# A change to a kernel

A Trainium2 kernel in raw Bass. Each change is traced through the code before it is run; then its result is given, and at the end why.

## The inputs

From the reference program:

~~~python
kernel_name = 'mk_metaformer_d1_conv_nhwc512_r4_fe1062'
_drawn_inputs = setup_inputs
def setup_inputs(seed: int=0):
    np.random.seed(seed)
    _w = jnp.asarray
    def _rec_inputs():
        import jax
        import jax.numpy as jnp
        _gk = jax.random.key(seed)
        x = -0.000125 + 0.9999 * jax.random.normal(jax.random.fold_in(_gk, 1), (16, 16, 16, 128), jnp.float32)
        return x
    x = _rec_inputs()
    def _L0_conv_setup():
        import jax, jax.numpy as jnp
        import numpy as np
        B, H, W, C = (16, 16, 16, 128)
        DIM, VDIM = (64, 64)
        key = jax.random.key(seed)
        ks = jax.random.split(key, 5)
        s = 0.02
        return {'x': jax.random.normal(ks[0], (B, H, W, C), jnp.float32), 'Wq': jax.random.normal(ks[1], (C, DIM), jnp.float32) * s, 'bq': jnp.zeros((DIM,), jnp.float32), 'Wk': jax.random.normal(ks[2], (C, VDIM), jnp.float32) * s, 'bk': jnp.zeros((VDIM,), jnp.float32), 'Wv': jax.random.normal(ks[3], (C, VDIM), jnp.float32) * s, 'bv': jnp.zeros((VDIM,), jnp.float32), 'Wr': jax.random.normal(ks[4], (DIM, C), jnp.float32) * s, 'br': jnp.zeros((C,), jnp.float32)}
    _L0_conv_all = _L0_conv_setup()
    _L0_conv_in = {k: v for k, v in _L0_conv_all.items() if k in ('Wq', 'bq', 'Wk', 'bk', 'Wv', 'bv', 'Wr', 'br')}
    del _L0_conv_all
    def _L0_ffn_setup():
        import jax, jax.numpy as jnp
        import numpy as np
        NUM_EXPERTS = 8
        TOP_K = 2
        key = jax.random.key(seed)
        ks = jax.random.split(key, 6)
        B, S, D, F, E = (2, 512, 128, 384, NUM_EXPERTS)
        scale = 0.02
        return {'x': jax.random.normal(ks[0], (B, S, D), dtype=jnp.float32), 'Wg': jax.random.normal(ks[1], (D, E), dtype=jnp.float32) * scale, 'W1': jax.random.normal(ks[2], (E, D, F), dtype=jnp.float32) * scale, 'W2': jax.random.normal(ks[3], (E, F, D), dtype=jnp.float32) * scale, 'W3': jax.random.normal(ks[4], (E, D, F), dtype=jnp.float32) * scale, 'b3': jax.random.normal(ks[5], (E, F), dtype=jnp.float32) * scale}
    _L0_ffn_all = _L0_ffn_setup()
    _L0_ffn_in = {k: v for k, v in _L0_ffn_all.items() if k in ('Wg', 'W1', 'W2', 'W3', 'b3')}
    del _L0_ffn_all
    return {'x': x, 'L0_conv_Wq': _L0_conv_in['Wq'], 'L0_conv_bq': _L0_conv_in['bq'], 'L0_conv_Wk': _L0_conv_in['Wk'], 'L0_conv_bk': _L0_conv_in['bk'], 'L0_conv_Wv': _L0_conv_in['Wv'], 'L0_conv_bv': _L0_conv_in['bv'], 'L0_conv_Wr': _L0_conv_in['Wr'], 'L0_conv_br': _L0_conv_in['br'], 'L0_ffn_Wg': _L0_ffn_in['Wg'], 'L0_ffn_W1': _L0_ffn_in['W1'], 'L0_ffn_W2': _L0_ffn_in['W2'], 'L0_ffn_W3': _L0_ffn_in['W3'], 'L0_ffn_b3': _L0_ffn_in['b3']}
def setup_inputs(seed=0):
    import zlib
    import numpy as np
    out = dict(_drawn_inputs(seed))
    spreads = {'L0_conv_bq': (0.0, 0.8),
     'L0_conv_bk': (0.0, 0.8),
     'L0_conv_bv': (0.0, 0.8),
     'L0_conv_br': (0.0, 0.1)}
    factors = {'L0_conv_Wq': 8.0,
     'L0_conv_Wk': 8.0,
     'L0_conv_Wv': 8.0,
     'L0_conv_Wr': 8.0,
     'L0_ffn_Wg': 8.0,
     'L0_ffn_W1': 7.884,
     'L0_ffn_W2': 7.832,
     'L0_ffn_W3': 7.863,
     'L0_ffn_b3': 8.0}
    for name, (base, spread) in spreads.items():
        noise = np.random.default_rng([zlib.crc32(name.encode()), seed]).standard_normal(out[name].shape)
        drawn = base * np.exp(spread * noise) if base else spread * noise
        out[name] = jnp.asarray(drawn.astype(out[name].dtype))
    for name, factor in factors.items():
        out[name] = (out[name] * factor).astype(out[name].dtype)
    return out
~~~

## The kernel

This version passes the check below. Parts that the changes do not touch are left out, as marked.

~~~python
from contextlib import ExitStack
import concourse.bass as bass
from concourse import mybir
F32 = mybir.dt.float32
F32R = mybir.dt.float32r
BF16 = mybir.dt.bfloat16
I32 = mybir.dt.int32
U32 = mybir.dt.uint32
ALU = mybir.AluOpType
ACT = mybir.ActivationFunctionType
AX = mybir.AxisListType
P = 128
LN_C_EPS = 1e-6
LN_T_EPS = 1e-5
def ds(start, size):
    return slice(start, start + size) if isinstance(start, int) else bass.ds(start, size)
class Step:
    def __init__(self, pair, offset):
        self.pair, self.offset = pair, offset
        self.par = offset % 2
        self.half = pair + offset // 2
        self.n = pair * 2 + offset
    def shift(self, k):
        return Step(self.pair, self.offset + k)
class Slot:
    def __init__(self, n, ring, tiles):
        self.n, self.size, self.tiles = n, ring, tiles
        self.par = n % 2
        self.ring = n % ring
        self.round = n // ring
    def shift(self, k):
        return Slot(self.n + k, self.size, self.tiles)
    def has(self, k):
        return 0 <= self.n + k < self.tiles
def build(nc, x, Wq, bq, Wk, bk, Wv, bv, Wr, br, Wg, W1, W2, W3, b3, out):
    B, H, W, C = x.shape
    TOK = B * H * W
    NT = TOK // P
    DIM = Wq.shape[1]
    VDIM = Wk.shape[1]
    E, _, F = W1.shape
    TPU = 4
    NU = NT // TPU
    IMG = H * W
    K = 2
    KF = F // P
    CE = C + E
    REGION = TOK + P
    NS = (K * TOK + E * (P - 1)) // P
    SPARE = NS - K * TOK // P
    LOADED_FIRST = 3
    TURNS = {4: {k: k - 2 for k in range(1, 8)},
# ... lines 53 to 56 left out
    FIRST_STEP = 4
    FINAL = 38
    PHASES = ((2, 0, 16), (4, 16, 32), (6, 32, 48), (7, 48, NS))
    PADS_BEHIND = 47
    MOST = max(end - first for _, first, end in PHASES)
    ROW = P + 2
    RING = 16
    RESULTS = 8
    LAST_RING = 4
    DEST, WEIGHT = P, P + 1
# ... lines 67 to 71 left out
    sorted_rows = nc.dram_tensor("sorted_rows", [E * REGION + SPARE * P, ROW], F32)
    result_rows = nc.dram_tensor("result_rows", [K * TOK + (E + SPARE) * P, P], F32)
    with ExitStack() as ctx:
        def sb(name, shape, dt=F32):
            return ctx.enter_context(nc.sbuf_tensor(name, shape, dt))
        def sem(name):
            return ctx.enter_context(nc.semaphore(name))
        bank = [ctx.enter_context(nc.psum_tensor(f"bank{i}", [P, 512], F32)) for i in range(8)]
# ... lines 80 to 123 left out
        rstd = sb("rstd", [P, 2, TPU])
        shift = sb("shift", [P, 2, TPU])
        xn = [sb(f"xn{i}", [P, TPU, C]) for i in range(2)]
        xn_t = sb("xn_t", [P, TPU * P])
# ... lines 128 to 180 left out
        act_rows = [sb(f"act_rows{i}", [P, F]) for i in range(2)]
        act_t = [sb(f"act_t{i}", [P, F]) for i in range(2)]
        UC = TPU * C
        both = sb("both", [P, NU * K * UC])
# ... lines 185 to 273 left out
        silu_ready = sem("silu_ready")
        act_ready = sem("act_ready")
        actt_ps = sem("actt_ps")
        act_t_ready = sem("act_t_ready")
        y_ps = sem("y_ps")
        y_sb = sem("y_sb")
        y_out = [sem(f"y_out{i}") for i in range(RING)]
# ... lines 281 to 284 left out
        POOL_CONSTS = 8
        RANK = 2 * CE
        COUNTS = 2 * CE
        EXPERT_LOADS = 16 * 2
        SCATTERS = K * TPU
        block = ctx.enter_context(nc.Block())
        def at_least(eng, semaphore, value):
            if not (isinstance(value, int) and value <= 0):
                eng.wait_ge(semaphore, value)
        def wait_in_front(eng, own, *waits):
            for semaphore, value in waits:
                eng.wait_ge(semaphore, value)
            eng.sem_inc(own, 1)
        def exists(u):
            return 0 <= u.n < NU
        def has_norms(m):
            return 0 <= m.n < NU + 3
        def mean_var_read(n):
            return [] if isinstance(n, int) and n <= 0 else [(shift_ready, n)]
        def wait_norms(eng, m):
            if exists(m.shift(-1)):
                eng.wait_ge(xn_ready, m.n)
            else:
                at_least(eng, tn_ready, m.n - 3)
        def run_units(iteration):
            for i in range(-3, NU + 1):
                iteration(Step(0, i))
        def slot_of_turn(i, k):
            n = TURNS.get(i.n, {}).get(k)
            return None if n is None else Slot(n, RING, NS)
        def late(s):
            return s.n >= FINAL
        def spare(s):
            return late(s) and (s.n - FINAL) % 2 == 1
        def h_of(s):
            return bank[0 if spare(s) else 5][:, 0:F]
        def g_of(s):
            return bank[1 if spare(s) else 6][:, 0:F]
        def act_t_of(s):
            return bank[2 if spare(s) else 7][:, 0:F]
        def rows_t_of(s):
            return bank[3][:, 0:P] if s.n > FINAL else bank[5][:, F:F + P]
        def experts_of_step(i):
            return {-1: (None, 0), 0: (1, 2), 1: (3, 4), 2: (5, 6), 3: (7, None)}.get(i.n, (None, None))
        def up_banks(e):
            return (bank[4], bank[5]) if e % 2 == 0 else (bank[6], bank[7])
        def wait_scattered(eng, u):
            if u.n >= 0:
                eng.wait_ge(scattered[u.par], 16 * SCATTERS * (u.half + 1))
        def pad_region(eng, e):
            n_rows = eng.value_load(count_i[0:1, e:e + 1], min_val=0, max_val=TOK)
            eng.dma_start(sorted_rows[ds(n_rows + e * REGION, P), :], pad_rows[:, e, :]).then_inc(pads_in, 16)
        @block.sync
        def _(sp):
            def load_x(u):
                at_least(sp, x_in[u.par], u.half * 16)
                sp.dma_start(x_all[:, ds(u.n * TPU, TPU), :].rearrange("p (b s) c -> p b (s c)", s=2),
                             x_tok[:, ds(u.n * 2, 2), :]).then_inc(x_in[u.par], 16)
# ... lines 343 to 348 left out
            def load_experts_of(first, last, done):
                sp.dma_start(w_raw[:, first:last, 0, :], W1[first:last].rearrange("e c f -> c e f")).then_inc(done, 16)
                sp.dma_start(w_raw[:, first:last, 1, :], W3[first:last].rearrange("e c f -> c e f")).then_inc(done, 16)
# ... lines 352 to 380 left out
            def load_results(u, k):
                at_least(sp, y_in[u.ring][k], u.round * 16)
                src = result_rows[ds(u.n * TPU * P + k * TOK, TPU * P), :]
                sp.dma_start(both[:, ds((u.n * K + k) * UC, UC)].rearrange("p (b m) -> p b m", b=2),
                             src.rearrange("(b p s) c -> p b (s c)", p=P, s=2)).then_inc(y_in[u.ring][k], 16)
            def load_half(k):
                for u in range(NU):
                    load_results(Slot(u, LAST_RING, NU), k)
# ... lines 389 to 397 left out
        def _(pe):
            def transpose_wq():
                pe.wait_ge(proj_in, 16 * 3)
                nc.tensor.transpose(bank[7][0:DIM, 0:P], wq[:], ident[:]).then_inc(wq_t_ps, 1)
            def weights_product():
                pe.wait_ge(wq_t_sb, 1)
                pe.wait_ge(wr_logits_sb, 2)
                nc.tensor.matmul(bank[3][:, 0:CE], wq_t[:], wr[:], start=True, stop=True).then_inc(wqr_ps, 1)
                pe.wait_ge(bq_wide_ready, 1)
                nc.tensor.matmul(bank[3][:, CE:2 * CE], bq_wide[:], wr[:], start=True, stop=True).then_inc(wqr_ps, 1)
            def transpose_wr():
                nc.tensor.transpose(bank[3][0:C, 0:DIM], wr[:, 0:C], ident[0:DIM, 0:DIM]).then_inc(wr_t_ps, 1)
            def mean_of_wg():
                pe.wait_ge(small_in, 16 * 3)
                pe.wait_ge(dve_consts, 2)
                nc.tensor.matmul(bank[6][:, 0:E], mean_of, wg[:], start=True, stop=True).then_inc(wg_mean_ps, 1)
            def logits_of_weights():
                pe.wait_ge(wg_mid_ready, 1)
                pe.wait_ge(wr_t_sb, 1)
                nc.tensor.matmul(bank[3][0:DIM, 2 * CE:2 * CE + E], wr_t, wg_mid[:],
                                 start=True, stop=True).then_inc(wr_logits_ps, 1)
                pe.wait_ge(br_wide_ready, 1)
                nc.tensor.matmul(bank[3][:, 2 * CE + E:2 * CE + 2 * E], br_wide, wg_mid[:],
                                 start=True, stop=True).then_inc(wr_logits_ps, 1)
            def transpose_xn(u):
                pe.wait_ge(xn_ready, u.n + 1)
                at_least(pe, exp_done, u.n)
                for t in range(TPU):
                    last = nc.tensor.transpose(bank[0][:, t * P:(t + 1) * P], xn[u.par][:, t, :], ident[:])
                last.then_inc(xnt_ps, 1)
            def project_kv(u):
                pe.wait_ge(xnt_sb, u.n + 1)
                nc.tensor.matmul(bank[0][:], wkv[:], xn_t[:], start=True, stop=True).then_inc(kv_ps, 1)
            def transpose_probs(u):
                pe.wait_ge(probs_ready, u.n + 1)
                at_least(pe, mix_sb, u.n)
                at_least(pe, count_read, sum(unit + 1 < u.n for unit, _, _ in PHASES))
                for t in range(TPU):
                    last = nc.tensor.transpose(bank[1][:, t * VDIM:(t + 1) * VDIM],
                                               probs[u.par][0:VDIM, t // 2, (t % 2) * P:(t % 2 + 1) * P],
                                               ident[0:VDIM, 0:VDIM])
                last.then_inc(pk_ps, 1)
            def weigh_tokens(u):
                pe.wait_ge(pk_sb, u.n + 1)
                for m in range(2):
                    for s in range(2):
                        last = nc.tensor.matmul(bank[1][:, 3 * P + m * VDIM:3 * P + (m + 1) * VDIM],
                                                xn[u.par][:, 2 * m + s, :],
                                                pk[:, 2 * m + s, :], start=(s == 0), stop=(s == 1))
                last.then_inc(xk_ps, 1)
            def mix_channels(u):
                pe.wait_ge(xk_sb, u.n + 1)
                at_least(pe, wqr_sb, 2)
                for m in range(2):
                    last = nc.tensor.matmul(bank[1][VDIM:P, m * CE:(m + 1) * CE],
                                            xk[:, m * VDIM:(m + 1) * VDIM], wqr[:], start=True, stop=True)
                last.then_inc(mix_ps, 1)
            def spread_br(u):
                at_least(pe, x1_ready, u.n)
                at_least(pe, x_logits_sb, min(u.n + 2, NU))
                at_least(pe, place_steps, u.n * 3 - 2)
                pe.wait_ge(br_ready, 1)
                for m in range(2):
                    nc.tensor.matmul(bank[2 + m][:, 0:2 * CE].rearrange("p (s c) -> p s c", s=2), ones_row[:],
                                     br_parts[:].unsqueeze(1).broadcast_to([P, 2, CE]), start=True, stop=False)
            def attend(u):
                pe.wait_ge(mix_sb, u.n + 1)
                for t in range(TPU):
                    m, s = t // 2, t % 2
                    o = bank[2 + m][:, s * CE:(s + 1) * CE]
                    last = nc.tensor.matmul(o, probs[u.par][VDIM:P, m, s * P:(s + 1) * P],
                                            mix[VDIM:P, m * CE:(m + 1) * CE], start=False, stop=(s == 1))
                last.then_inc(attn_ps, 1)
            def logits_of_x(u):
                at_least(pe, x1_ready, u.n - 1)
                at_least(pe, x_logits_sb, u.n)
                for t in range(TPU):
                    last = nc.tensor.matmul(bank[2][:, RANK + t * E:RANK + (t + 1) * E],
                                            xn_t[:, t * P:(t + 1) * P], wg_mid[:], start=True, stop=True)
                last.then_inc(x_logits_ps, 1)
            def count_rows(p):
                pe.wait_ge(rows_ready, PHASES[p][0] + 1)
                pe.wait_ge(mix_sb, min(PHASES[p][0] + 2, NU))
                nc.tensor.matmul(bank[1][:, COUNTS:COUNTS + E], all_ones[:], seen[:],
                                 start=True, stop=True).then_inc(counts_ps, 1)
            def rank(u):
                pe.wait_ge(member_ready, u.n + 1)
                pe.wait_ge(x1_ready, u.n + 1)
                o = bank[3][:, RANK:RANK + TPU * E]
                nc.tensor.matmul(o, earlier[:], member[:].rearrange("p t e -> p (t e)"),
                                 start=True, stop=False)
                nc.tensor.matmul(o.rearrange("p (t e) -> p t e", e=E), all_ones[:],
                                 seen[:].unsqueeze(1).broadcast_to([P, TPU, E]), start=False, stop=False)
                for t in range(TPU - 1):
                    rest = TPU - 1 - t
                    last = nc.tensor.matmul(o[:, (t + 1) * E:TPU * E].rearrange("p (t e) -> p t e", e=E), all_ones[:],
                                            member[:, t:t + 1, :].broadcast_to([P, rest, E]),
                                            start=False, stop=(rest == 1))
                last.then_inc(rank_ps, 1)
            def remake_up(e):
                pe.wait_ge(early_in if e < LOADED_FIRST else late_in, EXPERT_LOADS)
                pe.wait_ge(elim_ready, 1)
                pe.wait_ge(b3_in, 16)
                at_least(pe, up_lo_ready, e - 1)
                h, g = up_banks(e)
                nc.tensor.matmul(h[:, 0:F], elim[:], w_raw[:, e, 0, :], start=True, stop=True)
                nc.tensor.matmul(g[:, 0:F], elim[:], w_raw[:, e, 1, :], start=True, stop=False)
                nc.tensor.matmul(g[:, 0:F], b3_row[:, e, :], b3_in8[:], start=False, stop=True).then_inc(up_ps, 1)
            def keep_busy(n, o=bank[7]):
                for _ in range(n):
                    nc.tensor.matmul(o[:].rearrange("p (a b) -> p a b", a=4), all_ones[:],
                                     all_ones[:].unsqueeze(1).broadcast_to([P, 4, P]), start=True, stop=True)
            def transpose_rows(s):
                if s.n == FINAL + 1:
                    pe.wait_ge(place_steps, 3 * NU)
                pe.wait_ge(xs_in[s.ring], 16 * s.round + 16)
                nc.tensor.transpose(rows_t_of(s), xs[s.ring][:, 0:P], ident[:]).then_inc(xst_ps, 1)
            def up(s, j, e):
                w = [w_up[:, ds(e, 1), j, half, :].rearrange("p a f -> p (a f)") for half in range(2)]
                o = (h_of, g_of)[j](s)
                nc.tensor.matmul(o, xs_hi[s.par][:], w[0], start=True, stop=False)
                nc.tensor.matmul(o, xs_lo[s.par][:], w[0], start=False, stop=False)
                nc.tensor.matmul(o, xs_hi[s.par][:], w[1], start=False, stop=True).then_inc((h_ps, g_ps)[j], 1)
            def transpose_act(s):
                if s.n == FINAL + 1:
                    pe.wait_ge(x1_ready, NU)
                if s.n > FINAL:
                    pe.wait_ge(act_ready, s.n + 1)
                elif s.n == 0:
                    pe.wait_ge(act_ready, 1)
                else:
                    pe.wait_ge(act_t_ready, s.n)
                for k in range(KF):
                    last = nc.tensor.transpose(act_t_of(s)[:, k * P:(k + 1) * P],
                                               act_rows[s.par][:, k * P:(k + 1) * P], ident[:])
                last.then_inc(actt_ps, 1)
            def down(s, e):
                if s.n >= FINAL - 1:
                    pe.wait_ge(act_t_ready, s.n + 1)
                at_least(pe, y_sb, s.n)
                for k in range(KF):
                    last = nc.tensor.matmul(bank[4][:, 0:C], act_t[s.par][:, k * P:(k + 1) * P],
                                            w_down[:, ds(e, 1), k * C:(k + 1) * C].rearrange("p a c -> p (a c)"),
                                            start=(k == 0), stop=(k == KF - 1))
                last.then_inc(y_ps, 1)
            experts = {}
            def load_experts(p):
                _, first, end = PHASES[p]
                pe.wait_ge(table_ready, p + 1)
                _, values = nc.values_load_multi_w_load_instructions(
                    slot_expert[0:1, first:end], engines=(mybir.EngineType.PE,), min_val=0, max_val=E - 1,
                    skip_runtime_bounds_check_because="VectorE clamps slot_expert to 0 .. E-1 when it writes it")
                for i in list(experts):
                    if i < first - 6:
                        del experts[i]
                for i, value in enumerate(values):
                    experts[first + i] = value
            def turn(s):
                if s is None:
                    return
                if s.n == -1:
                    pe.wait_ge(up_lo_ready, E)
                    pe.wait_ge(down_in, 16 * KF)
                if s.has(-2):
                    transpose_act(s.shift(-2))
                if s.has(-3):
                    down(s.shift(-3), experts[s.n - 3])
                if s.has(0):
                    pe.wait_ge(xs_lo_ready, s.n + 1)
                if s.has(1):
                    transpose_rows(s.shift(1))
                if s.has(0):
                    if s.n == FINAL + 1:
                        pe.wait_ge(exp_done, NU)
                        pe.wait_ge(count_read, len(PHASES))
                    up(s, 0, experts[s.n])
                    if 0 < s.n <= FINAL:
                        pe.wait_ge(act_ready, s.n)
                    up(s, 1, experts[s.n])
            def iteration(i):
                later, new, old = i.shift(2), i.shift(1), i.shift(-1)
                warm_up = 0 <= i.n < FIRST_STEP
                middle, end = experts_of_step(i)
                turn(slot_of_turn(i, 0))
                if exists(i):
                    transpose_probs(i)
                if exists(old):
                    rank(old)
                if exists(new):
                    logits_of_x(new)
                for p, (unit, _, _) in enumerate(PHASES[:-1]):
                    if i.n - 2 == unit:
                        load_experts(p)
                turn(slot_of_turn(i, 1))
                if exists(i):
                    weigh_tokens(i)
                if i.n == -2:
                    transpose_wq()
                    transpose_wr()
                    mean_of_wg()
                if warm_up:
                    at_least(pe, up_lo_ready, 2 * i.n)
                    keep_busy(4)
                turn(slot_of_turn(i, 2))
                if exists(i):
                    mix_channels(i)
                if warm_up:
                    keep_busy(3)
                turn(slot_of_turn(i, 3))
                turn(slot_of_turn(i, 4))
                if exists(i):
                    spread_br(i)
                    attend(i)
                for p, (unit, _, _) in enumerate(PHASES):
                    if old.n == unit:
                        count_rows(p)
                if middle is not None:
                    remake_up(middle)
                turn(slot_of_turn(i, 5))
                if exists(later):
                    transpose_xn(later)
                if i.n == -1:
# ... lines 620 to 638 left out
        def _(act):
            for dst, src in ((wq[:], Wq), (wr[:, 0:C], Wr), (bq_col[:], bq.unsqueeze(1))):
                act.dma_start(dst, src).then_inc(proj_in, 16)
            for dst, src in ((wg[:], Wg), (br_col, br.unsqueeze(1)), (br_row[:, 0:C], br.partition_broadcast(2))):
                act.dma_start(dst, src).then_inc(small_in, 16)
            nc.scalar.preload_act_table_set("natural_log_exp_and_others")
            def copy_wq():
                act.wait_ge(wq_t_ps, 1)
                nc.scalar.activation(wq_t[:], bank[7][0:DIM, 0:P], ACT.Copy).then_inc(wq_t_sb, 1)
            def copy_products():
                act.wait_ge(wqr_ps, 2)
                nc.scalar.activation(wqr[:], bank[3][:, 0:CE], ACT.Copy).then_inc(wqr_sb, 1)
                nc.scalar.activation(bqr[:], bank[3][:, CE:2 * CE], ACT.Copy).then_inc(wqr_sb, 1)
            def copy_wr_t():
                act.wait_ge(wr_t_ps, 1)
                nc.scalar.activation(wr_t, bank[3][0:C, 0:DIM], ACT.Copy).then_inc(wr_t_sb, 1)
            def copy_logits_of_weights():
                act.wait_ge(wr_logits_ps, 2)
                nc.scalar.activation(wr[:, C:CE], bank[3][0:DIM, 2 * CE:2 * CE + E], ACT.Copy).then_inc(wr_logits_sb, 1)
                nc.scalar.activation(br_row[:, C:CE], bank[3][0:2, 2 * CE + E:2 * CE + 2 * E],
                                     ACT.Copy).then_inc(wr_logits_sb, 1)
            def round_br():
                act.wait_ge(small_in, 16 * 3)
                act.wait_ge(wr_logits_sb, 2)
                act.wait_ge(dve_consts, 3)
                nc.scalar.activation(ones_row[:], two_ones[:], ACT.Copy)
                nc.scalar.activation(br_hi[:], br_row[:], ACT.Copy).then_inc(br_hi_ready, 1)
            def normalise_x(u):
                act.wait_ge(shift_ready, u.n + 1)
                at_least(act, xk_ps, u.n - 1)
                for t in range(TPU):
                    last = nc.scalar.activation(xn[u.par][:, t, :],
                                                x_all[:, ds(u.n * TPU + t, 1), :].rearrange("p a c -> p (a c)"),
                                                ACT.Identity, bias=shift[:, 0, t:t + 1], scale=rstd[:, 0, t:t + 1])
                last.then_inc(xn_ready, 1)
            def copy_xnt(u):
                act.wait_ge(xnt_ps, u.n + 1)
                at_least(act, x_logits_ps, u.n)
                nc.scalar.activation(xn_t[:], bank[0][:], ACT.Copy).then_inc(xnt_sb, 1)
            def exp_kv(u):
                act.wait_ge(kv_bias, u.n + 1)
                at_least(act, probs_ready, u.n)
                for m in range(2):
                    last = nc.scalar.activation(exps[:, m, :], bank[0][:, m * IMG:(m + 1) * IMG], ACT.Exp,
                                                bias=exp_bias[:, m:m + 1], accum_out=exp_sum[:, m:m + 1])
                last.then_inc(exp_done, 1)
            def normalise_probs(u):
                act.wait_ge(inv_ready, u.n + 1)
                at_least(act, attn_ps, u.n - 1)
                for m in range(2):
                    last = nc.scalar.activation(probs[u.par][:, m, :], exps[:, m, :], ACT.Copy,
                                                scale=inv_sum[:, m:m + 1])
                last.then_inc(probs_ready, 1)
            def copy_pk(u):
                act.wait_ge(pk_ps, u.n + 1)
                at_least(act, xk_ps, u.n)
                nc.scalar.activation(pk[:], bank[1][:, 0:TPU * VDIM].rearrange("p (t v) -> p t v", t=TPU),
                                     ACT.Copy).then_inc(pk_sb, 1)
            def copy_xk(u):
                act.wait_ge(xk_ps, u.n + 1)
                at_least(act, mix_ps, u.n)
                nc.scalar.activation(xk[:], bank[1][:, 3 * P:4 * P], ACT.Copy).then_inc(xk_sb, 1)
            def normalise_t(u):
                act.wait_ge(shift_ready, u.n + 4)
                wait_scattered(act, u.shift(-2))
                for t in range(TPU):
                    last = nc.scalar.activation(
                        row_buf[u.par][:, t, :, 0:C - 1],
                        x1_all[:, ds(u.n * TPU + t, 1), 0:C - 1].broadcast_to([P, K, C - 1]),
                        ACT.Identity, bias=shift[:, 1, t:t + 1], scale=rstd[:, 1, t:t + 1])
                last.then_inc(tn_ready, 1)
            def round_weights(e):
                act.wait_ge(up_ps, e + 1)
                for j in range(2):
                    last = nc.scalar.activation(w_up[:, e, j, 0, :], up_banks(e)[j][:, 0:F], ACT.Copy)
                last.then_inc(up_hi_ready, 1)
            def rough_rstd(m):
                act.wait_ge(var_ready, m.n + 1)
                at_least(act, shift_ready, m.n)
                nc.scalar.activation(log_var[:], var_eps[:], ACT.Ln).then_inc(log_steps, 1)
                act.wait_ge(log_steps, m.n + 1)
                nc.scalar.activation(rough[:], log_var[:], ACT.Exp, scale=-0.5).then_inc(rough_ready, 1)
            def exp_gap(u):
                act.wait_ge(gap_ready, u.n + 1)
                nc.scalar.activation(gap_exp[:], gap_scaled[:], ACT.Exp).then_inc(gap_exp_ready, 1)
            def copy_rows_t(s):
                act.wait_ge(xst_ps, s.n + 1)
                at_least(act, g_ps, s.n - 1)
                nc.scalar.activation(xs_hi[s.par][:], rows_t_of(s), ACT.Copy).then_inc(xs_hi_ready, 1)
            def silu(s):
                act.wait_ge(h_ps, s.n + 1)
                at_least(act, act_ready, s.n - 1)
                nc.scalar.activation(silu_h[s.par][:], h_of(s), ACT.Silu).then_inc(silu_ready, 1)
            def scale_result(s):
                act.wait_ge(y_ps, s.n + 1)
                if s.has(-RESULTS):
                    last = s.shift(-RESULTS)
                    act.wait_ge(y_out[last.ring], last.round * 16 + 16)
                nc.scalar.activation(ys[s.n % RESULTS][:], bank[4][:, 0:C], ACT.Copy,
                                     scale=xs[s.ring][:, WEIGHT:WEIGHT + 1]).then_inc(y_sb, 1)
            def turn(s):
                if s is None:
                    return
                if s.has(-3):
                    scale_result(s.shift(-3))
                if s.has(1) and s.n >= FINAL:
                    copy_rows_t(s.shift(1))
                if s.has(0):
                    silu(s)
                if s.has(1) and s.n < FINAL:
                    copy_rows_t(s.shift(1))
            def iteration(i):
                later, new, old = i.shift(2), i.shift(1), i.shift(-1)
                middle, _ = experts_of_step(i)
                _, before = experts_of_step(old)
                turn(slot_of_turn(i, 0))
                if exists(i):
                    copy_pk(i)
                if i.n > FIRST_STEP:
                    nc.scalar.preload_act_table_set("natural_log_exp_and_others")
                if has_norms(later):
                    rough_rstd(later)
                if i.n < 0 and exists(later):
                    normalise_x(later)
                if i.n == -2:
                    copy_wq()
                    copy_wr_t()
                if exists(new):
                    exp_kv(new)
                if i.n == -1:
                    copy_xnt(later)
                    normalise_probs(new)
                    copy_logits_of_weights()
                    copy_products()
                    round_br()
                if exists(old):
                    exp_gap(old)
                if i.n >= FIRST_STEP:
                    nc.scalar.preload_act_table_set("silu_and_others")
                turn(slot_of_turn(i, 1))
                if exists(i):
                    copy_xk(i)
                turn(slot_of_turn(i, 2))
                if exists(old):
                    normalise_t(old)
                if before is not None:
                    round_weights(before)
                turn(slot_of_turn(i, 3))
                if i.n >= 0 and exists(later):
                    normalise_x(later)
                turn(slot_of_turn(i, 4))
                if i.n >= 0 and exists(new):
                    normalise_probs(new)
                turn(slot_of_turn(i, 5))
                turn(slot_of_turn(i, 6))
                if i.n != -1 and exists(later):
                    copy_xnt(later)
                turn(slot_of_turn(i, 7))
                if middle is not None:
                    round_weights(middle)
            run_units(iteration)
            for n in range(FINAL, NS + 3):
                turn(Slot(n, RING, NS))
            def store(u):
                act.wait_ge(res_ready, u.n + 1)
                act.dma_start(out_tok[:, ds(u.n * 2, 2), :],
                              both[:, ds((u.n * K + 1) * UC, UC)].rearrange("p (b m) -> p b m", b=2)
                              ).then_inc(out_done, 16)
            with act.Fori(0, NU // 2) as q:
                store(Step(q, 0))
                store(Step(q, 1))
            act.wait_ge(out_done, 16 * NU)
        @block.vector
        def _(dve):
            nc.vector.memset(all_ones[:], 1.0).then_inc(dve_consts, 1)
            nc.vector.memset(eps[:, 0], LN_C_EPS)
            nc.vector.memset(eps[:, 1], LN_T_EPS)
            nc.vector.memset(mean_var[:], 0.0)
            nc.vector.memset(seen[:], 0.0)
            nc.vector.memset(two_ones[:], 0.0)
            nc.vector.memset(br_parts[:].bitcast(F32), 0.0)
            nc.vector.memset(done_rows[:], 0.0)
            nc.vector.memset(mean_of, 1.0 / C).then_inc(dve_consts, 1)
            dve.wait_ge(dve_consts, 2)
            nc.vector.memset(two_ones[0:2, :], 1.0).then_inc(dve_consts, 1)
            def convert_consts():
                dve.wait_ge(pool_consts, POOL_CONSTS)
                nc.vector.tensor_copy(iota_e[:], iota_ei[:])
                nc.vector.tensor_copy(region[:], region_i[:])
                nc.vector.tensor_copy(ring_up[:], ring_upi[:])
                nc.vector.tensor_copy(slot_ids[:], slot_ids_i[:])
                nc.vector.memset(row_buf[0][:, :, :, C - 1], 1.0)
                nc.vector.memset(row_buf[1][:, :, :, C - 1], 1.0)
                nc.vector.tensor_scalar(elim[:], ident[:], ident[:, P - 1:P], None, ALU.subtract)
                nc.vector.memset(b3_row[:], 0.0).then_inc(dve_consts, 1)
                dve.wait_ge(dve_consts, 4)
# ... lines 835 to 837 left out
            def after(ins, semaphore, value):
                ins.then_inc(semaphore, 1)
                dve.wait_ge(semaphore, value)
# ... lines 841 to 860 left out
            def add_eps(m):
                at_least(dve, rough_ready, m.n)
                if exists(m):
                    dve.wait_ge(bn_c_steps, m.n * 2 + 2)
                at_least(dve, bn_t_steps, (m.n - 2) * 2)
                nc.vector.tensor_tensor(var_eps[:], mean_var[:, :, :, 1], eps[:], ALU.add).then_inc(var_ready, 1)
            def find_shift(m):
# ... lines 868 to 875 left out
                nc.vector.tensor_tensor(std_x[m.par][:], var_eps[:, 0], rstd[:, 0], ALU.mult)
                nc.vector.scalar_tensor_tensor(out=shift[:], in0=mean_var[:, :, :, 0], scalar=-1.0, in1=rstd[:],
                                               op0=ALU.mult, op1=ALU.mult).then_inc(shift_ready, 1)
            def split_br():
                dve.wait_ge(br_hi_ready, 1)
                nc.vector.tensor_tensor(br_lo[:], br_row[:], br_hi[:].bitcast(F32), ALU.subtract)
                after(nc.vector.tensor_scalar(br_first[:], br_hi[:].bitcast(F32), ident[0:2, 0:1], None, ALU.mult),
                      br_steps, 1)
                nc.vector.scalar_tensor_tensor(out=br_parts[0:2, :], in0=br_lo[:].bitcast(F32), scalar=ident[0:2, 1:2],
                                               in1=br_first[:], op0=ALU.mult, op1=ALU.add).then_inc(br_ready, 1)
            def add_mix_bias(u):
                dve.wait_ge(mix_ps, u.n + 1)
                at_least(dve, attn_ps, u.n)
                nc.vector.tensor_tensor(mix[VDIM:P, :].rearrange("p (m c) -> p m c", m=2),
                                        bank[1][VDIM:P, 0:2 * CE].rearrange("p (m c) -> p m c", m=2),
                                        bqr[VDIM:P, :].unsqueeze(1).broadcast_to([VDIM, 2, CE]),
                                        ALU.add).then_inc(mix_sb, 1)
            def max_kv(u):
                dve.wait_ge(kv_ps, u.n + 1)
                after(nc.vector.tensor_reduce(neg_max[:], bank[0][:].rearrange("p (m n) -> p m n", m=2), AX.X,
                                              ALU.max, negate=True), max_steps, u.n + 1)
                nc.vector.tensor_scalar(exp_bias[:], neg_max[:], bkv[:, 0:1], bkv[:, 0:1],
                                        ALU.subtract, ALU.add).then_inc(kv_bias, 1)
            def invert_sums(u):
                dve.wait_ge(exp_done, u.n + 1)
                at_least(dve, probs_ready, u.n)
                nc.vector.reciprocal(inv_sum[:], exp_sum[:]).then_inc(inv_ready, 1)
            def add_x(u):
                dve.wait_ge(attn_ps, u.n + 1)
                for m in range(2):
                    x = x1_all[:, ds(u.n * TPU + 2 * m, 2), :]
                    last = nc.vector.tensor_tensor(
                        x, bank[2 + m][:, 0:2 * CE].rearrange("p (s c) -> p s c", s=2)[:, :, 0:C], x, ALU.add)
                last.then_inc(x1_ready, 1)
            def scale_x_logits(u):
                dve.wait_ge(x_logits_ps, u.n + 1)
                nc.vector.tensor_tensor(x_logits[u.par][:],
                                        bank[2][:, RANK:RANK + TPU * E].rearrange("p (t e) -> p t e", e=E),
                                        std_x[u.par][:].unsqueeze(2).broadcast_to([P, TPU, E]),
                                        ALU.mult).then_inc(x_logits_sb, 1)
# ... lines 916 to 924 left out
            def choose_pair(u):
                for t in range(TPU):
                    last = nc.vector.max(top[:, t, :], logits[:, t, :])
                after(last, pick_steps, u.n * 3 + 1)
                nc.vector.tensor_tensor(gap[:], top[:, :, 1], top[:, :, 0], ALU.subtract)
            def scale_gap(u):
                dve.wait_ge(shift_ready, u.n + 4)
                nc.vector.tensor_tensor(gap_scaled[:], gap[:], rstd[:, 1], ALU.mult).then_inc(gap_ready, 1)
            def centre_wg():
                dve.wait_ge(small_in, 16 * 3)
                nc.vector.tensor_copy(br_wide, br_col.broadcast_to([C, P])).then_inc(br_wide_ready, 1)
                dve.wait_ge(wg_mean_ps, 1)
                nc.vector.tensor_tensor(wg_mid[:], wg[:], bank[6][:, 0:E], ALU.subtract).then_inc(wg_mid_ready, 1)
# ... lines 938 to 947 left out
            def split_up(e):
                dve.wait_ge(up_hi_ready, e + 1)
                for j in range(2):
                    last = nc.vector.tensor_tensor(w_up[:, e, j, 1, :], up_banks(e)[j][:, 0:F],
                                                   w_up[:].bitcast(F32)[:, e, j, 0, :], ALU.subtract)
                last.then_inc(up_lo_ready, 1)
            def weigh_and_place(u):
                rows_i = row_buf[u.par][:].bitcast(I32)
                wait_scattered(dve, u.shift(-2))
                dve.wait_ge(gap_exp_ready, u.n + 1)
                after(nc.vector.tensor_scalar(gap_den[:], gap_exp[:], 1.0, None, ALU.add), weight_steps, u.n * 2 + 1)
                after(nc.vector.reciprocal(row_buf[u.par][:, :, 0, WEIGHT], gap_den[:]), weight_steps, u.n * 2 + 2)
                nc.vector.tensor_tensor(row_buf[u.par][:, :, 1, WEIGHT], gap_exp[:], row_buf[u.par][:, :, 0, WEIGHT],
                                        ALU.mult)
                for k, way in ((0, TOK), (1, -TOK)):
                    nc.vector.scalar_tensor_tensor(
                        out=rows_i[:, :, k, DEST], in0=swapped[:], scalar=float(way),
                        in1=dest_ids[:, ds(u.n * TPU, TPU), k], op0=ALU.mult, op1=ALU.add)
                dve.wait_ge(rank_ps, u.n + 1)
                after(nc.vector.tensor_tensor(place[:], bank[3][:, RANK:RANK + TPU * E].rearrange("p (t e) -> p t e", e=E),
                                              region[:].unsqueeze(1).broadcast_to([P, TPU, E]), ALU.add),
                      place_steps, u.n * 3 + 1)
                after(nc.vector.tensor_tensor(place_of[:].rearrange("p (k t) e -> p k t e", k=K), chosen[:],
                                              place[:].unsqueeze(1).broadcast_to([P, K, TPU, E]), ALU.mult),
                      place_steps, u.n * 3 + 2)
                with nc.allow_low_precision("whole numbers below 2^24, and sums of up to four ones"):
                    nc.vector.tensor_reduce(position[u.par][:], place_of[:], AX.X, ALU.add)
                    after(nc.vector.tensor_reduce(member_sum[:], member[:].rearrange("p t e -> p e t"), AX.X, ALU.add),
                          place_steps, u.n * 3 + 3)
                nc.vector.tensor_tensor(seen[:], seen[:], member_sum[:], ALU.add).then_inc(rows_ready, 1)
            links = [0]
            def link(ins):
                links[0] += 1
                ins.then_inc(table_steps, 1)
            def linked():
                dve.wait_ge(table_steps, links[0])
            def share_rows(p):
                last = p == len(PHASES) - 1
                dve.wait_ge(counts_ps, p + 1)
                counts = bank[1][0:1, COUNTS:COUNTS + E]
                if last:
                    nc.vector.tensor_copy(count_i[:], counts).then_inc(count_ready, 1)
                link(nc.vector.tensor_scalar(count_up[:], counts, float(P - 1 if last else 0), None, ALU.add))
                linked()
                dve.sem_inc(count_read, 1)
                link(nc.vector.tensor_single_scalar(tiles_i[:], count_up[:], P.bit_length() - 1,
                                                    ALU.arith_shift_right))
                linked()
                nc.vector.tensor_scalar(skip_part[:], tiles_i[:], -float(P), float(REGION), ALU.mult, ALU.add)
                link(nc.vector.scalar_tensor_tensor(out=more_rows[:], in0=tiles_i[:], scalar=float(P),
                                                    in1=done_rows[:, 0:E], op0=ALU.mult, op1=ALU.subtract))
                linked()
                nc.vector.tensor_tensor(skip_rows[:], skip_part[:], done_rows[:, 1:E + 1], ALU.add)
                link(nc.vector.tensor_tensor(more_upto[:], up_to[:], more_rows[:].unsqueeze(1).broadcast_to([1, E, E]),
                                             ALU.mult))
                linked()
                link(nc.vector.tensor_reduce(more_end[:], more_upto[:], AX.X, ALU.add))
            def fill_slots(p):
                last = p == len(PHASES) - 1
                _, first, end = PHASES[p]
                n = end - first
                linked()
                nc.vector.tensor_tensor(taken[0][:], more_rows[:], more_end[:], ALU.subtract)
                link(nc.vector.tensor_tensor(past[:, 0:n], more_end[:].unsqueeze(1).broadcast_to([1, n, E]),
                                             slot_ids[:, 0:n].unsqueeze(2).broadcast_to([1, n, E]), ALU.is_le))
                linked()
                nc.vector.tensor_scalar(taken[1][:], taken[0][:], float(n * P), 0.0, ALU.add, ALU.max)
                nc.vector.tensor_reduce(slot_e[:, 0:n], past[:, 0:n], AX.X, ALU.add)
                link(nc.vector.tensor_tensor(past_rows[:, 0:n], past[:, 0:n],
                                             skip_rows[:].unsqueeze(1).broadcast_to([1, n, E]), ALU.mult))
                linked()
                nc.vector.tensor_tensor(taken[2][:], taken[1][:], more_rows[:], ALU.min)
                nc.vector.tensor_scalar(slot_expert[:, first:end], slot_e[:, 0:n], float(E - 1), None, ALU.min)
                link(nc.vector.tensor_reduce(slot_off[:, 0:n], past_rows[:, 0:n], AX.X, ALU.add))
                linked()
                link(nc.vector.scalar_tensor_tensor(out=slot_row[:, first:end], in0=slot_off[:, 0:n],
                                                    scalar=done_rows[:, 0:1], in1=slot_ids[:, 0:n],
                                                    op0=ALU.add, op1=ALU.add))
                linked()
                dve.sem_inc(table_ready, 1)
                if not last:
                    nc.vector.tensor_tensor(done_rows[:, 0:E], done_rows[:, 0:E], taken[2][:], ALU.add)
            def count_first_half():
                link(nc.vector.tensor_tensor(before_last[:], ring_up[:],
                                             more_end[:, E - 2:E - 1].broadcast_to([1, RING]), ALU.add))
                linked()
                link(nc.vector.tensor_single_scalar(ring_tiles[:], before_last[:], (P * RING).bit_length() - 1,
                                                    ALU.arith_shift_right))
                linked()
                nc.vector.tensor_scalar(first_half[:], ring_tiles[:], 1.0, 16.0, ALU.max,
                                        ALU.mult).then_inc(half_table, 1)
            def split_rows(s):
                dve.wait_ge(xs_hi_ready, s.n + 1)
                nc.vector.tensor_tensor(xs_lo[s.par][:], rows_t_of(s), xs_hi[s.par][:].bitcast(F32),
                                        ALU.subtract).then_inc(xs_lo_ready, 1)
            def gated(s):
                dve.wait_ge(silu_ready, s.n + 1)
                dve.wait_ge(g_ps, s.n + 1)
                at_least(dve, actt_ps, s.n - 1)
                nc.vector.tensor_tensor(act_rows[s.par][:], silu_h[s.par][:], g_of(s),
                                        ALU.mult).then_inc(act_ready, 1)
            def copy_act_t(s):
                dve.wait_ge(actt_ps, s.n + 1)
                at_least(dve, y_ps, s.n - 1)
                nc.vector.tensor_copy(act_t[s.par][:], act_t_of(s)).then_inc(act_t_ready, 1)
            def turn(s):
                if s is None:
                    return
                if s.has(-2):
                    copy_act_t(s.shift(-2))
                if s.has(1):
                    split_rows(s.shift(1))
                if s.has(0):
                    gated(s)
            def iteration(i):
                later, new, old = i.shift(2), i.shift(1), i.shift(-1)
                middle, _ = experts_of_step(i)
                _, before = experts_of_step(old)
                phase = [p for p, (unit, _, _) in enumerate(PHASES) if old.n == unit]
                turn(slot_of_turn(i, 0))
                if i.n < 0 and has_norms(later):
                    find_shift(later)
                if exists(new):
                    max_kv(new)
                if i.n >= 0 and has_norms(later):
                    find_shift(later)
                if exists(old):
                    scale_gap(old)
                turn(slot_of_turn(i, 1))
                if exists(new):
                    scale_x_logits(new)
                if i.n == -1:
                    stats_of_x(i.shift(3))
                    add_eps(i.shift(3))
                turn(slot_of_turn(i, 2))
                if exists(new):
                    invert_sums(new)
                if i.n == -1:
                    convert_consts()
                    split_br()
                if exists(old):
                    weigh_and_place(old)
                turn(slot_of_turn(i, 3))
                if exists(i):
                    add_mix_bias(i)
                turn(slot_of_turn(i, 4))
                if i.n != -1 and exists(i.shift(3)):
                    stats_of_x(i.shift(3))
                turn(slot_of_turn(i, 5))
                if exists(i):
                    add_logits(i)
                    choose_pair(i)
                    add_x(i)
                for p in phase:
                    share_rows(p)
                turn(slot_of_turn(i, 6))
                if exists(i):
                    stats_of_x1(i)
                if i.n != -1 and has_norms(i.shift(3)):
                    add_eps(i.shift(3))
                if i.n == -2:
                    dve.wait_ge(proj_in, 16 * 3)
                    nc.vector.tensor_copy(bq_wide[:], bq_col[:].broadcast_to([DIM, P])).then_inc(bq_wide_ready, 1)
                    dve.wait_ge(kv_in, 16 * 4)
                    centre_wg()
                for p in phase:
                    fill_slots(p)
                turn(slot_of_turn(i, 7))
                if exists(i):
                    choose_experts(i)
                for e in (before, middle):
                    if e is not None:
                        split_up(e)
            run_units(iteration)
            for n in range(FINAL, NS + 3):
                turn(Slot(n, RING, NS))
                if n == FINAL:
                    count_first_half()
            def add_half(u, k, done):
                x1 = x1_all[:, ds(u.n * TPU, TPU), :].rearrange("p t c -> p (t c)")
                y = both[:, ds((u.n * K + k) * UC, UC)]
                dve.wait_ge(y_in[u.ring][k], u.round * 16 + 16)
                if k == 1:
                    dve.wait_ge(half_ready, NU)
                nc.vector.tensor_tensor(y if k == 1 else x1, x1, y, ALU.add).then_inc(done, 1)
            for k, done in ((0, half_ready), (1, res_ready)):
                for u in range(NU):
                    add_half(Slot(u, LAST_RING, NU), k, done)
        @block.gpsimd
        def _(pool):
            nc.gpsimd.memset(ident[:], 0.0)
            nc.gpsimd.memset(earlier[:], 1.0)
            nc.gpsimd.memset(pad_rows[:], 0.0).then_inc(pool_steps, 1)
            pool.wait_ge(pool_steps, 1)
            nc.gpsimd.affine_select(out=ident[:], in_=ident[:], compare_op=ALU.not_equal, fill=1.0, base=0,
                                    pattern=[[-1, P]], channel_multiplier=1).then_inc(pool_consts, 1)
            nc.gpsimd.affine_select(out=earlier[:], in_=earlier[:], compare_op=ALU.is_gt, fill=0.0, base=0,
                                    pattern=[[1, P]], channel_multiplier=-1).then_inc(pool_consts, 1)
            nc.gpsimd.iota(iota_ei[:], [[1, E]], base=0, channel_multiplier=0).then_inc(pool_consts, 1)
            nc.gpsimd.iota(region_i[:], [[REGION, E]], base=0, channel_multiplier=0).then_inc(pool_consts, 1)
# ... lines 1148 to 1163 left out
            def scatter_result(s):
                wait_in_front(pool, waited_pool, (y_sb, s.n + 1))
                nc.gpsimd.indirect_dma_start(
                    out=result_rows.ap(),
                    out_offset=bass.IndirectOffsetOnAxis(ap=xs[s.ring][:].bitcast(I32)[:, DEST:DEST + 1], axis=0),
                    in_=ys[s.n % RESULTS][:], in_offset=None).then_inc(y_out[s.ring], 16)
            def turn(s):
                if s is None:
                    return
                if s.has(-4):
                    scatter_result(s.shift(-4))
            def iteration(i):
                old = i.shift(-1)
                for k in range(8):
                    turn(slot_of_turn(i, k))
                    if exists(old) and 3 <= k < 7:
                        scatter_rows(old, 2 * (k - 3), 2 * (k - 2))
# ... lines 1181 to 1183 left out
INPUTS = ("x", "L0_conv_Wq", "L0_conv_bq", "L0_conv_Wk", "L0_conv_bk", "L0_conv_Wv", "L0_conv_bv", "L0_conv_Wr",
          "L0_conv_br", "L0_ffn_Wg", "L0_ffn_W1", "L0_ffn_W2", "L0_ffn_W3", "L0_ffn_b3")
def kernel(**inputs):
# ... lines 1187 to 1191 left out
    for name in INPUTS:
        a = np.ascontiguousarray(inputs[name])
        arrays[f"{name}_dram"] = a
        args.append(nc.dram_tensor(f"{name}_dram", a.shape, mybir.dt.from_np(a.dtype), kind="ExternalInput").ap())
    out = nc.dram_tensor("out_dram", inputs["x"].shape, F32, kind="ExternalOutput").ap()
# ... lines 1197 to 1200 left out
~~~

## The check

Each version is built for the chip and then run in the instruction-level simulator with its race detector on. The run must end, and the outputs must be finite and agree with the reference within bounds. A version can fail by a data race, a semaphore race, a deadlock, NaN or inf, wrong values, a read of memory that it has not written, or a refusal by the build. The simulator fills memory that was never written with NaN and refuses most reads of bytes that still belong to an earlier tile.

## Change 1, to the kernel above

~~~diff
--- before.py
+++ after.py
@@ -729,6 +729,10 @@
                 act.wait_ge(h_ps, s.n + 1)
                 at_least(act, act_ready, s.n - 1)
                 nc.scalar.activation(silu_h[s.par][:], h_of(s), ACT.Silu).then_inc(silu_ready, 1)
+            def copy_act_t(s):
+                act.wait_ge(actt_ps, s.n + 1)
+                at_least(act, y_ps, s.n - 1)
+                nc.scalar.activation(act_t[s.par][:], act_t_of(s), ACT.Copy).then_inc(act_t_ready, 1)
             def scale_result(s):
                 act.wait_ge(y_ps, s.n + 1)
                 if s.has(-RESULTS):
@@ -741,6 +745,8 @@
                     return
                 if s.has(-3):
                     scale_result(s.shift(-3))
+                if s.has(-2):
+                    copy_act_t(s.shift(-2))
                 if s.has(1) and s.n >= FINAL:
                     copy_rows_t(s.shift(1))
                 if s.has(0):
@@ -1046,15 +1052,9 @@
                 at_least(dve, actt_ps, s.n - 1)
                 nc.vector.tensor_tensor(act_rows[s.par][:], silu_h[s.par][:], g_of(s),
                                         ALU.mult).then_inc(act_ready, 1)
-            def copy_act_t(s):
-                dve.wait_ge(actt_ps, s.n + 1)
-                at_least(dve, y_ps, s.n - 1)
-                nc.vector.tensor_copy(act_t[s.par][:], act_t_of(s)).then_inc(act_t_ready, 1)
             def turn(s):
                 if s is None:
                     return
-                if s.has(-2):
-                    copy_act_t(s.shift(-2))
                 if s.has(1):
                     split_rows(s.shift(1))
                 if s.has(0):
~~~

### Trace

1. Hunks, in order.
 - ScalarE gains `copy_act_t(s)`: waits `actt_ps`, `y_ps`; reads bank 7 or 2; writes `act_t[s.par]`; increments `act_t_ready`.
 - ScalarE `turn` calls it for s-2 between `scale_result` and the late `copy_rows_t`.
 - VectorE loses the function and its call, the first entry of its turn.

2. Operands. `nc.scalar.activation(act_t[s.par][:], act_t_of(s), ACT.Copy)` reads [128, 384] F32 from PSUM and writes F32 SBUF. The Trainium skill's PSUM page lets ScalarE read PSUM, and copy appears in every activation table set, so the loaded Silu or Exp set serves. No allocation changes. Legal.

3. Deadlock? ScalarE turn 2 has `copy_act_t(0)`, needing `actt_ps` 1. TensorE turn 2 starts with `transpose_act(0)`, waiting `act_ready` 1. VectorE turn 0 gives that after `silu(0)` of ScalarE turn 0.
 In turn 20 `scale_result(17)` needs `y_ps` 18, from `down(17)`, issued after `transpose_act(18)`, which needs `act_t_ready` 18 from ScalarE turn 19. Each edge points backwards or to earlier work in the same turn. In the last turn, NS+2, `has(-2)` is false and slot NS-1 was copied in turn NS+1. No cycle appears.

4. Overwrites of `act_t`: copy s waits `y_ps` >= s-1, so `down(s-2)`, the last reader of that parity, has finished. `down(20)` in turn 23 follows `transpose_act(21)`, which waited `act_t_ready` 21. From 37 on, `down` waits s+1 itself. Closed.

5. Banks 7 and 2: `transpose_act(21)` rewrites bank 7 after `act_t_ready` 21, so copy 20 is done. Slot 39 uses bank 2. Slot 40 uses bank 7 in turn 42, after `down(38)` of turn 41 waited `act_t_ready` 39. No conflict between engines.

6. What else did the old increment carry? VectorE ran `gated(s)` in turn s and `copy_act_t(s-1)` in turn s+1. Its queue is strict FIFO, so `act_t_ready` at s came after `gated(s)`. The branch `pe.wait_ge(act_t_ready, s.n)` in `transpose_act` therefore also stood for "act_rows of slot s is written". From ScalarE, copy s-1 waits only `actt_ps` s and `y_ps` s-2, neither of which speaks of `gated(s)`.

7. Does TensorE learn of `gated(s)` otherwise? `transpose_act(s)` is in turn s+2. In turn s+1 stands `if 0 < s.n <= FINAL: pe.wait_ge(act_ready, s.n)`.
 - s=0: the transpose waits `act_ready` 1 directly.
 - s=1: turn 2 waits `act_ready` 2, which is `gated(1)`.
 - s=20: turn 21 waits 21, which is `gated(20)`.
 - s=37: turn 38 waits 38, which is `gated(37)`.
 - s=38: turn 39 fails `39 <= 38`, so there is no wait. `transpose_act(38)` itself has 38 > 38 false, so it takes `act_t_ready` 38 rather than `act_ready` 39.
 - s=39 and later: `act_ready` s+1 directly.

8. Slot 38 alone is open; the remaining paths are tested. TensorE turn 39 waits `xs_lo_ready` 40, from `split_rows(39)`; VectorE turn 38 issues that before `gated(38)`. `exp_done`, `count_read`, `place_steps` and `x1_ready` concern token units. `h_ps` and `g_ps` come from TensorE itself.
 ScalarE turn 39 runs `scale_result(36)`, `copy_act_t(37)`, `copy_rows_t(40)`, `silu(39)`. The only wait there on `act_ready` is in `silu(39)`: value 38, i.e. `gated(37)`, and it stands after the copy. `copy_act_t(37)` follows `silu(38)`, but `gated(38)` is a consumer of that silu, not a predecessor of the copy. `xs_lo_ready` 41 would cover it, but TensorE waits on it in turn 40 after `transpose_act(38)`.

9. So `transpose_act(38)` reads `act_rows[0]` with no order against `gated(38)` writing it with `act_rows[s.par]`. `gated(38)` also waits `g_ps` 39, so the write comes late in turn 38, yet no schedule is needed: the edge is missing.

10. Bank 6: `up(40, 1)` rewrites what `gated(38)` reads. TensorE turn 40 first waits `xs_lo_ready` 41, from `split_rows(40)` of VectorE turn 39, after `gated(38)`. Closed. `silu_h` is still guarded by `silu`'s `act_ready` wait. Unseen lines are not needed for this.

11. Weighing: ring, banks and order of turns hold; the hand-over slot FINAL loses the only edge from VectorE's write of `act_rows[0]` to TensorE's read. A race detector should report an unordered write and read there, ahead of any value comparison. The forecast is a data race.

Verdict before the run: it fails with a data race (chance of passing: 5 in 100).

### Result

The version failed with a data race.

~~~text
RaceCondition: Single-core race (core 0)
READ(act_rows0) without proper synchronization with prior op WRITE(act_rows0) which is DVE instruction #639, but this READ is only synchronized with DVE instructions through #638.
Prior Instruction I-8845 : DVE TensorTensor wait:S[actt_ps]>=37 out=[dt.float32@act_rows0_set:[[384, 128], [1, 384]]] in=[dt.float32@both_set+512:[[8192, 128], [1, 384]], dt.float32@bank6_set:[[512, 128], [1, 384]]] op=AluOpType.mult  update:S[act_ready]++1
Current Instruction I-4430 :  PE Matmult wait:S[act_t_ready]>=38 out=[dt.float32@bank7_set:[[512, 128], [1, 128]]] in=[dt.float32@ident_set:[[128, 128], [1, 128]], dt.float32@act_rows0_set:[[384, 128], [1, 128]]] start_tensor_calc=True stop_tensor_calc=True is_transpose=True tile_size=(128, 128) tile_position=(0, 0) 
~~~

## Trying a fix

Step 9 found this fault. The message's PE read is `transpose_act(38)` with `act_t_ready` >= 38; its unordered DVE write #639 is `gated(38)` with `actt_ps` >= 37. A repair can supply `act_ready` 39 and keep `act_t_ready` 38, which protects bank 7 from overwriting before copy 37.

~~~diff
--- before.py
+++ after.py
@@ -522,5 +522,7 @@
                 if s.n == FINAL + 1:
                     pe.wait_ge(x1_ready, NU)
-                if s.n > FINAL:
+                if s.n == FINAL:
+                    pe.wait_ge(act_t_ready, s.n)
+                if s.n >= FINAL:
                     pe.wait_ge(act_ready, s.n + 1)
                 elif s.n == 0:
~~~

`gated(38)` is the 39th increment of `act_ready`, so the new wait orders its write before the read, while the kept wait orders ScalarE's copy of bank 7. `gated(38)` needs only `silu(38)`, `up(38, 1)` and `transpose_act(36)`, all earlier than TensorE turn 40, so no cycle arises. Slots 1 to 37 keep the waits of step 7. Left-out lines could rely on the old VectorE order, a small remaining risk. Chance of passing: 90 in 100.

The patched version passed the check.

The run confirms that the two waits for slot 38 close the race and that no second fault shows in the simulator; the patched version was not run on a chip. The patch cures the fault and orders no more than the data need. The copy stays on ScalarE, and the transpose of slot 38 gives up only a start before its rows are written.

## Why change 1 failed

A semaphore incremented by a compute instruction proves the compute that stands before its increment on the incrementing engine, with what that engine had waited for, and that set changes when the instruction changes engine. Before the change VectorE's strict FIFO queue put the multiply ahead of the copy, and that protected the transpose.

A chip is exposed too: the Trainium skill's overview says engines synchronise only through semaphores, and unsynchronised access to one memory is a real hazard. Whether stale rows would be read is not run.

The trace in hindsight. Steps 6 to 9 decided it, and they hold: the lost queue order, then slot 38 as the one slot without another `act_ready` wait. The message confirms the buffer, the wait value and the writer. The patched version's passing run found nothing against steps 3 to 5 and 10 in the simulator.

To carry over. When an instruction that increments a semaphore moves to another engine, list every earlier read, write and wait on the old queue that waiters on that semaphore relied on, and check each slot at the boundaries of conditional waits such as `s.n <= FINAL`.
